# Cross-attention, a second attention and capacity-limited expert routing

A Trainium2 kernel in raw Bass, and a series of changes to it. Each change is traced through the code, then its result is given.

A prologue normalises `x`, projects the queries and splits them into bf16 high and low parts held in views of `kstack[1]`, from which `qstack[0]` and `q_dram` are filled. A pipeline of `B + 2` = 18 steps follows, each with `NCH` = 13 slots: step u projects keys and values of batch u, attends batch u - 1 and finishes the batch before it, with buffers chosen by `par`. The sync engine stacks key parts and reloads contexts, while the tensor, scalar and vector engines walk the same slots and GpSimd forms low parts of contexts and probabilities. After that, `ROUNDS` = 4 groups of two row tiles pass through the second attention and the experts, and the sync engine stores the rows of `out`. Everything is ordered by hand-written semaphores whose counts grow over the whole run.

## The inputs

The reference program's inputs, by name, type and shape:

~~~text
x: float32 [16, 64, 256]
ctx_1024: float32 [16, 1601, 256]
L0_xattn_Wq: float32 [256, 256]
L0_xattn_bq: float32 [256]
L0_xattn_Wk: float32 [256, 256]
L0_xattn_bk: float32 [256]
L0_xattn_Wv: float32 [256, 256]
L0_xattn_bv: float32 [256]
L0_xattn_Wo: float32 [256, 256]
L0_xattn_bo: float32 [256]
L0_attn_Wqkv: float32 [256, 768]
L0_attn_bqkv: float32 [768]
L0_attn_Wout: float32 [256, 256]
L0_attn_bout: float32 [256]
L0_ffn_wg: float32 [256, 8]
L0_ffn_W: float32 [8, 256, 256]
L0_ffn_b: float32 [8, 256]
~~~

## The kernel

This version passes the check below. Parts that the changes do not touch are left out, as marked.

~~~python
import numpy as np
import concourse.bass as bass
from concourse import mybir
from contextlib import ExitStack
P = 128
D = 256
KT = D // P
HEADS = 16
DH = D // HEADS
B = 16
SQ = 64
SK = 1601
NCH = -(-SK // P)
SKP = SK + SK % 2
LAST = SK - (NCH - 1) * P
HP = HEADS // 2
TILES = B * SQ // P
E = 8
CAP = B * SQ // E
EPS = 1e-5
VW = 66
OW = 65
NPAR = 4
NSB = 2
QSENT = 16 * 3 * 4
QFIRST = 16 * 3 * 4
HALF = TILES // 2
LANES = 2
ROUNDS = TILES // LANES
C_ID, C_TRI, C_MASK, C_J, C_DESC, C_ROPE = 0, 128, 256, 264, 266, 274
NCONST = C_ROPE + 2 * DH
NPIECE = -(-SK // 512)
KUNITS = KT * NPIECE
VUNITS = -(-NCH // 2)
NKV = KUNITS + VUNITS
FULL = SK // 512
MUNITS = 2 * (4 * FULL + 1)
NM = MUNITS + 2
KV_SLOTS = [[0, 1], [2, 3], [8, 9], [4, 5], [6], [10, 7], [], [11], [12], [13], [], [], [14]]
M_COUNT = [0, 0, 0, 3, 1, 2, 2, 4, 4, 3, 2, 2, 3]
M_SLOTS = [list(range(sum(M_COUNT[:k]), sum(M_COUNT[:k + 1]))) for k in range(NCH)]
PE_ORDER, PE_FIRST = '0mKm1mwWKm', 'K0RmmKm1wKWm'
DVE_ORDER, DVE_FIRST = 'mpammKmK', 'KmapmKKmm'
ACT_ORDER, ACT_FIRST = '0K1K', 'KR0K1K'
LOW_AT = [0, 0, 0, 4]
SHIFT_SLOT = 10
SHIFT_POS = [M_SLOTS[SHIFT_SLOT][0], NM - 1]
def max_unit(m):
    half, nth = divmod(m, 4 * FULL + 1)
    if nth < 4 * FULL:
        return [(0, 4 * half + nth // FULL, nth % FULL)]
    rest = SK - FULL * 512
    return [(j * rest, 4 * half + j, FULL) for j in range(4)]
def q_at(hp):
    return 2 * (hp % 4) + hp // 4
def front_pos(m):
    return m + (m >= SHIFT_POS[0])
KV_POS = {u: n for n, u in enumerate(u for slot in KV_SLOTS for u in slot)}
GPS_CHUNKS = [2, 4, 5, 6, 7, 8, 9, 10, 11, 12]
DVE_CHUNKS = [k for k in range(NCH) if k not in GPS_CHUNKS]
LAST_GPS = [0, 3, 6, 9]
LAST_DVE = [k for k in range(NCH) if k not in LAST_GPS]
def piece(n):
    return n * 512, min(512, SK - n * 512)
def keys_of(k):
    return k * P, (P if k < NCH - 1 else LAST)
ONES2 = float(np.array([0x3F803F80], np.uint32).view(np.float32)[0])
class Step:
    def __init__(self, i, u):
        self.i, self.u, self.par = i, u, u % 2
        self.front = i is not None or u < B
        self.attend = i is not None or 1 <= u <= B
        self.tail = i is not None or u >= 2
    def at(self, n, c):
        return n * self.u + c if self.i is None else self.i * (2 * n) + (n * self.u + c)
    def half(self, c):
        return self.u // 2 + c if self.i is None else self.i + (self.u // 2 + c)
def low_chunks(step, back):
    last = step.i is None and step.u - back == B - 1
    return (LAST_GPS, LAST_DVE) if last else (GPS_CHUNKS, DVE_CHUNKS)
def wait(eng, sem, step, n, c):
    if step.i is None and n * step.u + c <= 0:
        return
    assert n * step.u + c > 0
    eng.wait_ge(sem, step.at(n, c))
def run_steps(emit, last):
    for u in range(last):
        emit(Step(None, u))
def last_use(k, slots_now, slots_before):
    for j in range(k - 1, -1, -1):
        if slots_now[j] == slots_now[k]:
            return j
    n = len(slots_before)
    for j in range(n - 1, -1, -1):
        if slots_before[j] == slots_now[k]:
            return j - n
    raise ValueError(k)
S_BANK = [h % NSB for h in range(2 * NCH)]
P_SLOT = [[(k + par) % NPAR for k in range(NCH)] for par in range(2)]
S_PREV = [last_use(h, S_BANK, S_BANK) for h in range(2 * NCH)]
P_PREV = [[last_use(k, P_SLOT[par], P_SLOT[1 - par]) for k in range(NCH)] for par in range(2)]
def build(nc, x, ctxT, wqT, wkT, wvT, bqk, woT, wqkv, wout, brows, wg, weT, be, consts, ones2, out):
    f32, bf16 = mybir.dt.float32, mybir.dt.bfloat16
    ALU, ACT, AX = mybir.AluOpType, mybir.ActivationFunctionType, mybir.AxisListType
    ctx = ExitStack()
    with ctx:
        def sb(name, shape, dt=f32):
            return ctx.enter_context(nc.sbuf_tensor(name, shape, dt))
        def sem(name):
            return ctx.enter_context(nc.semaphore(name))
# ... lines 111 to 134 left out
        orec = sb("orec", [P, HP])
        w_f = [att_all[:, n * KT * D:(n + 1) * KT * D].rearrange("p (k n) -> p k n", k=KT) for n in range(2)]
        w_hi = [sb(f"w_hi{n}", [P, KT, D], bf16) for n in range(2)]
        w_lo = [sb(f"w_lo{n}", [P, KT, D], bf16) for n in range(2)]
        bcol = sb("bcol", [P, 2, KT])
        bq4 = sb("bq4", [P, KT])
        wq_sb = prob[0][:, 0:KT * D].rearrange("p (k n) -> p k n", k=KT)
        h0 = prob[1][:, :].rearrange("p (t n) -> p t n", n=D)
        h0T = [cbuf[1][:, k, 0:B * SQ] for k in range(KT)]
        qT = [prob[2], prob[3]]
        qbd_hi = kstack[1][:, 0:4, :].rearrange("p a n -> p (a n)")[:, 0:B * 2 * P]\
            .rearrange("p (b t c) -> p b t c", b=B, t=KT)
        qbd_lo = kstack[1][:, 4:8, :].rearrange("p a n -> p (a n)")[:, 0:B * 2 * P]\
            .rearrange("p (b t c) -> p b t c", b=B, t=KT)
        q_dram = nc.dram_tensor("q_stacked", [B, 96, HP, P], bf16, kind="Internal").ap()
        st0 = sb("st0", [P, TILES, 6])
        mv0 = sb("mv0", [P, TILES, 2])
        ve0 = sb("ve0", [P, TILES])
        rs0 = sb("rs0", [P, TILES])
        wo_sb = sb("wo_sb", [P, KT, D])
        wqkv_sb = sb("wqkv_sb", [P, KT, 3 * D])
        wqkv_low = sb("wqkv_low", [P, KT, 3 * D], bf16)
        wout_sb = sb("wout_sb", [P, KT, D])
        wg_sb = sb("wg_sb", [P, KT, E])
# ... lines 159 to 167 left out
        def carve(n):
            r = min(r for r in range(len(rooms)) if used[r] + n <= rooms[r].shape[1])
            used[r] += n
            return rooms[r][:, used[r] - n:used[r]]
# ... lines 172 to 184 left out
        def lane_tiles(name, shape):
            return [sb(f"{name}_{n}", shape) for n in lanes]
# ... lines 187 to 194 left out
        ps_kv = ctx.enter_context(nc.psum_tensor("ps_kv", [P, 2, 512], f32))
        ps_front = ctx.enter_context(nc.psum_tensor("ps_front", [P, 2, 512], f32))
        ps_score = ctx.enter_context(nc.psum_tensor("ps_score", [P, NSB, 512], f32))
        ps_out = ctx.enter_context(nc.psum_tensor("ps_out", [P, 2, 512], f32))
        f_bank = [[pair[:, n, :] for n in range(2)] for pair in (ps_kv, ps_front)]
        b_bank = [[pair[:, n, :] for n in range(2)] for pair in (ps_score, ps_out)]
        ld_ones, ld_ones2, qT_rdy, qbd_hi_rdy = (sem(n) for n in ("ld_ones", "ld_ones2", "qT_rdy", "qbd_hi_rdy"))
        ld_x, ld_x2, ld_c, ld_w, ld_wq, ld_b, ld_t, ld_e = (
            sem(n) for n in ("ld_x", "ld_x2", "ld_c", "ld_w", "ld_wq", "ld_b", "ld_t", "ld_e"))
        ones_set, chain0, var0_rdy, rs0_rdy = (sem(n) for n in ("ones_set", "chain0", "var0_rdy", "rs0_rdy"))
        fills_set = sem("fills_set")
        h0_rdy, h0T_ps, h0T_rdy, q_ps, qbd_lo_rdy, q_sent, w_rdy = (
            sem(n) for n in ("h0_rdy", "h0T_ps", "h0T_rdy", "q_ps", "qbd_lo_rdy", "q_sent", "w_rdy"))
        c_loaded = [sem("c_loaded0"), sem("c_loaded1")]
        q_loaded = sem("q_loaded")
        k_stacked = [sem(f"k_stacked{hp}") for hp in range(HP)]
# ... lines 211 to 233 left out
        def added(p, n):
            return p * E + n
        def values(eng, p, back=0):
            due = [p * LANES + (n + 1 - back * LANES) for n in lanes]
            return due if isinstance(p, int) else [eng.snap(value) for value in due]
        def rounds(eng, emit):
            emit(0, values(eng, 0), None)
            with eng.Fori(1, ROUNDS) as p:
                emit(p, values(eng, p), values(eng, p, 1))
            emit(ROUNDS, None, values(eng, ROUNDS, 1))
        block = ctx.enter_context(nc.Block())
        def high(a):
            return a.bitcast(bf16)[:, 1::2]
        def kv_bank(step, u):
            return ps_kv[:, (KV_POS[u] + NKV * step.par) % 2, :]
        def c_high(par, k, n0, n):
            return cbuf[par][:, k, :].bitcast(bf16)[:, 2 * n0 + 1:2 * (n0 + n):2]
        def p_high(slot, c0, n):
            return prob[slot][:, :].bitcast(bf16)[:, 2 * c0 + 1:2 * (c0 + n):2]
        @block.sync
        def _(sp):
            sp.dma_start(x_all[:, 0:HALF * D].rearrange("p (t d) -> p t d", t=HALF),
                         x.rearrange("(t p) d -> p t d", p=P)[:, 0:HALF, :]).then_inc(ld_x, 16)
            sp.dma_start(wq_sb, wqT.rearrange("(k p) n -> p k n", p=P)).then_inc(ld_wq, 16)
            sp.dma_start(cbuf[0][:, :, :], ctxT[0].rearrange("(k p) n -> p k n", p=P)).then_inc(c_loaded[0], 16)
            def steps(step):
                par = step.par
                nxt = step.at(1, 2)
                wait(sp, score_done, step, 2 * NCH, -2 * NCH)
                if step.u:
                    sp.dma_start(qstack[par][0:96, :, :], q_dram[step.u]).then_inc(q_loaded, 16)
                for t in range(KT):
                    wait(sp, kv_free, step, NKV, KV_POS[NPIECE * (t + 1) - 1] + 1)
                    for r in range(4):
                        for g, src in enumerate((khigh, klow, khigh)):
                            sp.dma_start(kstack[par][32 * g:32 * g + 32, 4 * t + r, 0:SK],
                                         src[32 * r:32 * r + 32, t, 0:SK]).then_inc(k_stacked[4 * t + r], 16)
                if step.u == 0:
                    sp.wait_ge(q_sent, QSENT)
                    sp.dma_start(kstack[1][96:98, :, :].rearrange("p a n -> p (a n)").bitcast(f32), ones2)\
                        .then_inc(ld_ones2, 16)
                if step.i is not None or step.u + 2 < B:
                    wait(sp, kv_done, step, NKV, NKV)
                    src = ctxT[nxt] if step.i is None else ctxT[bass.ds(nxt, 1)][0]
                    sp.dma_start(cbuf[par][:, :, :], src.rearrange("(k p) n -> p k n", p=P))\
                        .then_inc(c_loaded[par], 16)
            sp.dma_start(kstack[0][96:98, :, :].rearrange("p a n -> p (a n)").bitcast(f32), ones2).then_inc(ld_ones, 16)
            sp.wait_ge(q_ps, 4)
            sp.dma_start(cbuf[1][:, :, :], ctxT[1].rearrange("(k p) n -> p k n", p=P)).then_inc(c_loaded[1], 16)
            for g, parts in enumerate((qbd_hi, qbd_hi, qbd_lo)):
                sp.wait_ge(qbd_lo_rdy if g == 2 else qbd_hi_rdy, KT)
                for r in range(4):
                    sp.dma_start(qstack[0][32 * g:32 * g + 32, 2 * r:2 * r + 2, :], parts[32 * r:32 * r + 32, 0, :, :])\
                        .then_inc(q_loaded, 16)
            run_steps(steps, B)
            sp.wait_ge(kv_done, NKV * B)
            for k in range(KT):
                sp.dma_start(we_sb[k].rearrange("p (e n) -> p e n", e=E),
                             weT.rearrange("e (k p) n -> k p e n", p=P)[k]).then_inc(ev["out"] if k else ld_e, 16)
            with sp.Fori(0, ROUNDS) as p:
                due = values(sp, p)
                for n in lanes:
                    row = sp.snap(p * (LANES * P) + n * P)
                    sp.wait_ge(ev["y"], due[n])
                    sp.wait_ge(ld_x, 16)
                    sp.wait_ge(ld_x2, 16)
                    sp.dma_start(out[bass.ds(row, P), :], b_y[n]).then_inc(ev["out"], 16)
            sp.wait_ge(ev["out"], 16 * TILES + 16)
        @block.gpsimd
        def _(pool):
            nc.gpsimd.memset(ones_f[:, :], 1.0).then_inc(ones_set, 1)
            nc.gpsimd.memset(half_neg[:, :], -0.5).then_inc(ones_set, 1)
            pool.wait_ge(ones_set, 2)
            for half in range(2):
                cols = slice(HALF * half, HALF * half + HALF)
                pool.wait_ge(var0_rdy, half + 1)
                nc.gpsimd.tensor_tensor(rs0[:, cols], ve0[:, cols], half_neg[:, cols], ALU.pow).then_inc(rs0_rdy, 1)
            pool.wait_ge(h0_rdy, TILES)
            def low_context(par, quarter):
                k, (a, n) = quarter // 2, ((0, 801), (801, 800))[quarter % 2]
                nc.gpsimd.tensor_tensor(clow[par][:, k, a:a + n], cbuf[par][:, k, a:a + n], c_high(par, k, a, n),
                                        ALU.subtract).then_inc(clow_done, 1)
            pool.wait_ge(c_loaded[0], 16)
            for quarter in range(4):
                low_context(0, quarter)
            pool.dma_start(wo_sb[:, :, :], woT.rearrange("(k p) n -> p k n", p=P)).then_inc(ld_t, 16)
            pool.dma_start(wqkv_sb[:, :, :], wqkv.rearrange("(k p) n -> p k n", p=P)).then_inc(ld_t, 16)
            pool.dma_start(wout_sb[:, :, :], wout.rearrange("(k p) n -> p k n", p=P)).then_inc(ld_t, 16)
            pool.dma_start(wg_sb[:, :, :], wg.rearrange("(k p) n -> p k n", p=P)).then_inc(ld_t, 16)
            pool.dma_start(be_sb[:, :], be).then_inc(ld_t, 16)
            pool.dma_start(brow[:, :, :].rearrange("p a n -> p (a n)"), brows.partition_broadcast(P)).then_inc(ld_t, 16)
            pool.wait_ge(ld_t, 16 * 6)
            for k in range(KT):
                nc.gpsimd.tensor_tensor(wqkv_low[:, k, :], wqkv_sb[:, k, :], high(wqkv_sb[:, k, :]), ALU.subtract)\
                    .then_inc(wqkv_rdy, 1)
            def steps(step):
                par = step.par
                if step.i is not None or step.u + 1 < B:
                    pool.wait_ge(c_loaded[1 - par], ctx_value(step))
                    wait(pool, kv_done, step, NKV, 0)
                    for quarter in range(4):
                        if LOW_AT[quarter] == 0 or not step.attend:
                            low_context(1 - par, quarter)
                if step.attend:
                    b = 1 - par
                    for nth, k in enumerate(low_chunks(step, 1)[0]):
                        if step.i is not None or step.u + 1 < B:
                            for quarter in range(4):
                                if nth and LOW_AT[quarter] == nth:
                                    low_context(1 - par, quarter)
                        _, n = keys_of(k)
                        slot = P_SLOT[b][k]
                        wait(pool, exp_done, step, 2 * NCH, 2 * k + 2 - 2 * NCH)
                        wait(pool, pv_done, step, NCH, P_PREV[b][k] + 1 - NCH)
                        nc.gpsimd.tensor_tensor(plow[slot][0:n, :], prob[slot][0:n, :], p_high(slot, 0, HP * P)[0:n],
                                                ALU.subtract).then_inc(plow_gps, 1)
            def ctx_value(step):
                loads = 16 * ((step.u + 1) // 2 + 1)
                return loads if step.i is None else step.i * 16 + loads
            run_steps(steps, B + 2)
            def inverse_roots(a, due):
                for n in lanes:
                    pool.wait_ge(ev["var" + a], due[n])
                    nc.gpsimd.tensor_tensor(rs[a][n][:, :], ve[a][n][:, :], half_neg[:, 0:1], ALU.pow)\
                        .then_inc(ev["rs" + a], 1)
            def low_rows(a, low, rows, high_rows, due):
                for n in lanes:
                    pool.wait_ge(ev[f"h{a}H"], due[n])
                    nc.gpsimd.tensor_tensor(flat3(low[n]), flat3(rows[n]), flat3(high_rows[n]), ALU.subtract)\
                        .then_inc(ev[f"h{a}L"], 1)
            def emit(p, front, back):
                if front:
                    for dst, src, row, done in ((f_rows, att_all, 0, "att_b"), (f_x, x_all, 1, "xb")):
                        for n in lanes:
                            if back:
                                pool.wait_ge(ev["h1T_ps" if row == 0 else "res"], back[n])
                            col = p * (LANES * D) + n * D
                            rows = src[:, col:col + D] if isinstance(p, int) else src[:, bass.ds(pool.snap(col), D)]
                            nc.gpsimd.tensor_tensor(dst[n], rows, brow[:, row, :], ALU.add).then_inc(ev[done], 1)
                if back:
                    inverse_roots("2", back)
                if front:
                    inverse_roots("1", front)
                if back:
                    low_rows("2", b_low, b_T, b_high, back)
                if front:
                    low_rows("1", f_low, f_T, f_high, front)
                    if back is None:
                        pool.wait_ge(ld_e, 16)
                        pool.wait_ge(ev["out"], 16)
                        for k in range(KT):
                            for a in range(0, E * D, 4 * D):
                                w = we_sb[k][:, a:a + 4 * D]
                                nc.gpsimd.tensor_tensor(we_low[k][:, a:a + 4 * D], w, high(w), ALU.subtract)\
                                    .then_inc(we_rdy, 1)
                    for n in lanes:
                        pool.wait_ge(ev["x1"], front[n])
                        if back:
                            pool.wait_ge(ev["x2"], back[n])
                        nc.gpsimd.tensor_tensor(b_res[n], f_x[n], brow[:, 5, :], ALU.add).then_inc(ev["res"], 1)
            pool.wait_ge(att_done, 2 * B)
            rounds(pool, emit)
        @block.tensor
        def _(pe):
            pe.wait_ge(ld_c, 16)
            for t in range(TILES):
                pe.wait_ge(h0_rdy, t + 1)
                if t >= 2:
                    pe.wait_ge(h0T_rdy, t - 1)
                for k in range(KT):
                    mm = nc.tensor.transpose(ps_front[:, t % 2, k * P:(k + 1) * P],
                                             h0[:, t % 4, k * P:(k + 1) * P], ident)
                mm.then_inc(h0T_ps, 1)
            pe.wait_ge(ld_wq, 16)
            for half in range(2):
                pe.wait_ge(h0T_rdy, HALF * (half + 1))
                for o in range(KT):
                    for k, hT in enumerate(h0T):
                        mm = nc.tensor.matmul(ps_score[:, half, :] if o == 0 else ps_out[:, half, :],
                                              wq_sb[:, k, o * P:(o + 1) * P], hT[:, half * 512:half * 512 + 512],
                                              start=(k == 0), stop=(k == KT - 1))
                    mm.then_inc(q_ps, 1)
            pe.wait_ge(w_rdy, 4)
            def project(step, u):
# ... lines 418 to 437 left out
                mm.then_inc(kv_done, 1)
            def max_scores(step, m):
                par = step.par
                ps = ps_front[:, front_pos(m) % 2, :]
                bank_free(step, front_pos(m))
                if m == 0:
                    wait(pe, q_loaded, step, 16, QFIRST)
                for at, hp, n in max_unit(m):
                    n0, nn = piece(n)
                    if n == 0:
                        wait(pe, k_stacked[hp], step, 48, 48)
                    mm = nc.tensor.matmul(ps[:, at:at + nn], qstack[par][0:96, q_at(hp), :],
                                          kstack[par][0:96, hp, n0:n0 + nn], start=True, stop=True)
                mm.then_inc(m_done, 1)
            def bank_free(step, pos, back=0):
                pos, back = (pos - 2, back) if pos >= 2 else (pos - 2 + NM, back + 1)
                if pos in SHIFT_POS:
                    wait(pe, shift_copied, step, 2, SHIFT_POS.index(pos) + 1 - 2 * back)
                else:
                    wait(pe, m_free, step, MUNITS, pos - (pos > SHIFT_POS[0]) + 1 - MUNITS * back)
            def shift_rows(step, half, back):
                wait(pe, shift_ready, step, 2, half + 1 - 2 * back)
                bank_free(step, SHIFT_POS[half], back)
                for j in range(4):
                    mm = nc.tensor.matmul(ps_front[96:98, SHIFT_POS[half] % 2, j * P:(j + 1) * P],
                                          mparts[:, 4 * half + j, :], ident_bf[:, :], start=True, stop=True,
                                          tile_position=(0, 96))
                mm.then_inc(shift_done, 1)
# ... lines 466 to 500 left out
            def steps(step):
                def weigh_part(k, half):
                    if k >= 2 and step.attend:
                        weigh(step, k - 2, 1, half)
                    if k < 2 and step.tail:
                        weigh(step, NCH - 2 + k, 2, half)
                for k in range(NCH):
                    ms = list(M_SLOTS[k]) if step.front else []
                    kv = list(KV_SLOTS[k]) if step.front else []
                    if k == 0 and step.front:
                        pe.wait_ge(c_loaded[step.par], step.half(1) * 16)
                        wait(pe, clow_done, step, 4, 4)
                    if k == 0 and step.i is None and step.u == 1:
                        pe.wait_ge(fills_set, 2)
                        pe.wait_ge(ld_ones, 16)
                    if k == 0 and step.u == 2:
                        pe.wait_ge(ld_ones2, 16)
                    if k == SHIFT_SLOT and step.front:
                        shift_rows(step, 0, 0)
                    for what in PE_FIRST if k == 0 else PE_ORDER:
                        if what == "m" and ms:
                            max_scores(step, ms.pop(0))
                        if what == "K" and kv:
                            project(step, kv.pop(0))
                        if what == "R" and step.attend:
                            shift_rows(step, 1, 1)
                        if what in "01" and step.attend:
                            score_half(step, 2 * k + int(what))
                        if what in "wW":
                            weigh_part(k, "wW".index(what))
            run_steps(steps, B + 2)
            def transposes(dst, src, need, done, value):
                pe.wait_ge(ev[need], value)
                for j in range(src.shape[1] // P):
                    mm = nc.tensor.transpose(dst[:, j * P:(j + 1) * P], src[:, j * P:(j + 1) * P], ident)
                mm.then_inc(ev[done], 1)
            def product(dst, lhsT, rhs, done):
                for k in range(KT):
                    mm = nc.tensor.matmul(dst, lhsT[:, k, :], rhs(k), start=(k == 0), stop=(k == KT - 1))
                mm.then_inc(done, 1)
            def product3(dst, rows_high, rows_low, w, w_low, done, low_event, value):
                for k in range(KT):
                    for part, rhs in enumerate((high(w(k)), w_low(k))):
                        nc.tensor.matmul(dst, rows_high[:, k, :], rhs, start=(k == 0 and part == 0), stop=False)
                pe.wait_ge(ev[low_event], value)
                for k in range(KT):
                    mm = nc.tensor.matmul(dst, rows_low[:, k, :], high(w(k)), start=False, stop=(k == KT - 1))
                mm.then_inc(done, 1)
            def experts(n, pair, value):
                if pair == 0:
                    pe.wait_ge(ev["h2H"], value)
                cols = slice(2 * pair * D, 2 * (pair + 1) * D)
                product3(b_bank[n][pair % 2], b_high[n], b_low[n], lambda k: we_sb[k][:, cols],
                         lambda k: we_low[k][:, cols], e_ps[pair], "h2L", value)
# ... lines 555 to 557 left out
            pe.wait_ge(wqkv_rdy, KT)
            pe.wait_ge(ones_set, 2)
            def emit(p, front, back):
                for n in lanes if back else ():
# ... lines 562 to 634 left out
        def _(act):
            act.dma_start(cst[:, :], consts).then_inc(ld_c, 16)
            act.dma_start(x_all[:, HALF * D:TILES * D].rearrange("p (t d) -> p t d", t=HALF),
                          x.rearrange("(t p) d -> p t d", p=P)[:, HALF:TILES, :]).then_inc(ld_x2, 16)
            act.dma_start(bcol[:, :, :], bqk).then_inc(ld_b, 16)
            act.dma_start(w_f[0][:, :, :], wkT.rearrange("(k p) n -> p k n", p=P)).then_inc(ld_w, 16)
            act.dma_start(w_f[1][:, :, :], wvT.rearrange("(k p) n -> p k n", p=P)).then_inc(ld_w, 16)
            for t in range(TILES):
                act.wait_ge(h0T_ps, t + 1)
                for k, hT in enumerate(h0T):
                    cp = nc.scalar.copy(hT[:, t * P:(t + 1) * P], ps_front[:, t % 2, k * P:(k + 1) * P])
                cp.then_inc(h0T_rdy, 1)
            act.wait_ge(ld_w, 32)
            for n in range(2):
                nc.scalar.copy(w_hi[n][:, :, :], w_f[n][:, :, :]).then_inc(w_rdy, 1)
            for half in range(2):
                for o in range(KT):
                    act.wait_ge(qT_rdy, KT * half + o + 1)
                    for j in range(2):
                        cp = nc.scalar.activation(
                            qbd_hi[:, half * HALF * 2:(half + 1) * HALF * 2, o, j * SQ:(j + 1) * SQ],
                            qT[o][:, half * 512:half * 512 + 512].rearrange("p (b q) -> p b q", q=SQ), ACT.Copy,
                            scale=jmask[:, j:j + 1])
                    cp.then_inc(qbd_hi_rdy, 1)
            def send_q(n):
                g, r = divmod(n, 4)
                parts = qbd_lo if g == 2 else qbd_hi
                act.wait_ge(qbd_lo_rdy if g == 2 else qbd_hi_rdy, 2 * KT)
                act.dma_start(q_dram[:, 32 * g:32 * g + 32, 2 * r:2 * r + 2, :].rearrange("b q t c -> q b (t c)"),
                              parts[32 * r:32 * r + 32, :, :, :].rearrange("q b t c -> q b (t c)")).then_inc(q_sent, 16)
            def high_part(step, u):
                par = step.par
                wait(act, kv_done, step, NKV, KV_POS[u] + 1)
                if u < KUNITS:
                    t, n = divmod(u, NPIECE)
                    n0, nn = piece(n)
                    if n == 0:
                        for r in range(4):
                            wait(act, k_stacked[4 * t + r], step, 48, 0)
                    nc.scalar.activation(khigh[:, t, n0:n0 + nn], kv_bank(step, u)[:, 0:nn], ACT.Identity,
                                         bias=bcol[:, 1, t:t + 1]).then_inc(high_done, 1)
                else:
                    c0 = 2 * (u - KUNITS)
                    nch = min(2, NCH - c0)
                    rows = P if c0 + nch < NCH else LAST
                    if u == KUNITS:
                        wait(act, pv_done, step, NCH, -NCH)
                    nc.scalar.copy(vstack[par][0:rows, c0:c0 + nch, :, 0:32],
                                   kv_bank(step, u)[0:rows, 0:nch * D].rearrange("p (c h d) -> p c h d", c=nch, h=HP))\
                        .then_inc(high_done, 1)
            def exponentials(step, h):
                k, e = divmod(h, 2)
                b = 1 - step.par
                _, nn = keys_of(k)
                slot = P_SLOT[b][k]
                wait(act, score_done, step, 2 * NCH, h + 1 - 2 * NCH)
                if e == 0:
                    wait(act, pv_done, step, NCH, P_PREV[b][k] + 1 - NCH)
                nc.scalar.activation(prob[slot][0:nn, e * 512:e * 512 + 512], ps_score[0:nn, S_BANK[h], :], ACT.Exp)\
                    .then_inc(exp_done, 1)
            def copy_shift(step, half, back):
                wait(act, shift_done, step, 2, half + 1 - 2 * back)
                nc.scalar.copy(qstack[(step.par + back) % 2][96:98, half::2, :],
                               ps_front[96:98, SHIFT_POS[half] % 2, :].rearrange("p (h c) -> p h c", h=4))\
                    .then_inc(shift_copied, 1)
            def steps(step):
                for k in range(NCH):
                    kv = list(KV_SLOTS[k]) if step.front else []
                    if k == SHIFT_SLOT and step.front:
                        copy_shift(step, 0, 0)
                    if k == 2 and step.tail:
                        wait(act, pv_done, step, NCH, -NCH)
                        nc.scalar.copy(osb2[:, :, :], ps_out[:, :, 0:4 * OW]).then_inc(out_copied, 1)
                    if step.u == 0 and 1 <= k <= 6:
                        send_q(2 * k - 2)
                        send_q(2 * k - 1)
                    for what in ACT_FIRST if k == 0 else ACT_ORDER:
                        if what == "K" and kv:
                            high_part(step, kv.pop(0))
                        if what == "R" and step.attend:
                            copy_shift(step, 1, 1)
                        if what in "01" and step.attend:
                            exponentials(step, 2 * k + int(what))
            run_steps(steps, B + 2)
            def evacuate(dst, src, need, done, value):
                act.wait_ge(ev[need], value)
                nc.scalar.copy(dst, src).then_inc(ev[done], 1)
            def transposed(rows, src, name, due, high_rows=None):
                for n in lanes:
                    evacuate(flat3(rows[n]), src[n][:, 0:D], name + "T_ps", name + "T", due[n])
                    if high_rows:
                        nc.scalar.copy(flat3(high_rows[n]), src[n][:, 0:D]).then_inc(ev[name + "H"], 1)
            def emit(p, front, back):
                if back:
                    transposed(b_T, [a[0] for a in b_bank], "att2", back)
                if front:
                    transposed(f_T, [a[0] for a in f_bank], "att", front)
                if back:
                    transposed(b_T, [a[0] for a in b_bank], "h2", back, b_high)
                if front:
                    transposed(f_T, [a[0] for a in f_bank], "h1", front, f_high)
                for n in lanes if back else ():
                    act.wait_ge(ev["lneg"], back[n])
                    nc.scalar.activation(ex[n][:, :], lg[n][:, :], ACT.Exp, bias=lneg[n][:, :],
                                         accum_out=lsum[n][:, :])\
                        .then_inc(ev["ex"], 1)
                for n in lanes if front else ():
                    evacuate(flat3(qkT[n]), f_bank[n][0], "rT_ps", "rT", front[n])
                for n in lanes if back else ():
                    evacuate(wT[n][:, :], weights_T(n), "wT_ps", "wT", back[n])
                for n in lanes if front else ():
                    for g in range(2):
                        act.wait_ge(ev[f"sub{g}"], front[n])
                        e = nc.scalar.activation(sc[n][:, g, :], sc[n][:, g, :], ACT.Exp)
                    e.then_inc(ev["exp"], 1)
                for n in lanes if front else ():
                    for g in range(2):
                        act.wait_ge(ev[f"pT_ps{g}"], front[n])
                        cp = nc.scalar.copy(flat3(pT[n])[:, g * 512:(g + 1) * 512], f_bank[n][g])
                    cp.then_inc(ev["pT"], 1)
            rounds(act, emit)
        @block.vector
        def _(dve):
            count = [0]
            def link(ins):
                count[0] += 1
                ins.then_inc(chain0, 1)
                dve.wait_ge(chain0, count[0])
            for p in range(2):
                nc.vector.memset(vstack[p][:, :, :, 64:66], 1.0).then_inc(fills_set, 1)
            dve.wait_ge(ld_b, 16)
            nc.vector.tensor_scalar_mul(bq4[:, :], bcol[:, 0, :], DH ** -0.5)
            dve.wait_ge(ld_c, 16)
            nc.vector.tensor_copy(ident_bf[:, :], ident)
            for half, loaded in enumerate((ld_x, ld_x2)):
                tiles = range(HALF * half, HALF * half + HALF)
                dve.wait_ge(loaded, 16)
                for t in tiles:
                    st = nc.vector.bn_stats(st0[:, t, :], x_all[:, t * D:(t + 1) * D])
                link(st)
                for t in tiles:
                    ag = nc.vector.bn_aggr(mv0[:, t, :], st0[:, t, :])
                link(ag)
                cols = slice(HALF * half, HALF * half + HALF)
                nc.vector.tensor_scalar_add(ve0[:, cols], mv0[:, cols, 1], EPS).then_inc(var0_rdy, 1)
            for half in range(2):
                tiles = range(HALF * half, HALF * half + HALF)
                dve.wait_ge(rs0_rdy, half + 1)
                for t in tiles:
                    if t >= 4:
                        dve.wait_ge(h0T_ps, t - 3)
                    nc.vector.tensor_scalar(h0[:, t % 4, :], x_all[:, t * D:(t + 1) * D], mv0[:, t, 0:1],
                                            rs0[:, t:t + 1], ALU.subtract, ALU.mult).then_inc(h0_rdy, 1)
            dve.wait_ge(w_rdy, 2)
            for n in range(2):
                nc.vector.tensor_tensor(w_lo[n][:, :, :], w_f[n][:, :, :], w_hi[n][:, :, :], ALU.subtract)\
                    .then_inc(w_rdy, 1)
            for half in range(2):
                cols = slice(half * 512, half * 512 + 512)
                for o in range(KT):
                    dve.wait_ge(q_ps, KT * half + o + 1)
                    nc.vector.tensor_scalar(qT[o][:, cols], (ps_score if o == 0 else ps_out)[:, half, :], DH ** -0.5,
                                            bq4[:, o:o + 1], ALU.mult, ALU.add).then_inc(qT_rdy, 1)
                for o in range(KT):
                    dve.wait_ge(qT_rdy, KT * half + o + 1)
                    dve.wait_ge(qbd_hi_rdy, KT * half + o + 1)
                    for j in range(2):
                        part = (slice(None), slice(half * HALF * 2, (half + 1) * HALF * 2), o, slice(j * SQ, (j + 1) * SQ))
# ... lines 803 to 806 left out
            def low_prob(step, k):
                b = 1 - step.par
                _, nn = keys_of(k)
                slot = P_SLOT[b][k]
                wait(dve, exp_done, step, 2 * NCH, 2 * k + 2 - 2 * NCH)
                wait(dve, pv_done, step, NCH, P_PREV[b][k] + 1 - NCH)
                nc.vector.tensor_tensor(plow[slot][0:nn, :], prob[slot][0:nn, :], p_high(slot, 0, HP * P)[0:nn],
                                        ALU.subtract).then_inc(plow_dve, 1)
            def low_part(step, u):
                par = step.par
                wait(dve, high_done, step, NKV, KV_POS[u] + 1)
                if u < KUNITS:
# ... lines 819 to 823 left out
                    nc.vector.scalar_tensor_tensor(klow[:, t, n0:n0 + nn], kv_bank(step, u)[:, 0:nn], bcol[:, 1, t:t + 1],
                                                   khigh[:, t, n0:n0 + nn], ALU.add, ALU.subtract).then_inc(kv_free, 1)
                else:
                    c0 = 2 * (u - KUNITS)
# ... lines 828 to 854 left out
            def attended(step):
                wait(dve, out_copied, step, 1, -1)
                nc.vector.reciprocal(orec[:, :], osb[:, :, 64])
                nc.vector.tensor_tensor(osum[:, :, :], osb[:, :, 0:32], osb[:, :, 32:64], ALU.add).then_inc(out_summed, 1)
                wait(dve, out_summed, step, 1, -1)
                col = step.half(-1) * D
# ... lines 861 to 868 left out
            def steps(step):
                for k in range(NCH):
                    ms = list(M_SLOTS[k]) if step.front else []
                    kv = list(KV_SLOTS[k]) if step.front else []
                    for what in DVE_FIRST if k == 0 else DVE_ORDER:
                        if what == "m" and ms:
                            maximum(step, ms.pop(0))
                        if what == "K" and kv:
                            low_part(step, kv.pop(0))
                        if what == "p" and step.attend and k >= 1 and k - 1 in low_chunks(step, 1)[1]:
                            low_prob(step, k - 1)
                        if what == "a" and k == 3 and step.tail:
                            attended(step)
                if step.attend and NCH - 1 in low_chunks(step, 1)[1]:
                    low_prob(step, NCH - 1)
            run_steps(steps, B + 2)
            def tt(out_, a, b, op, done, value, need=()):
                for name in need:
                    dve.wait_ge(ev[name], value)
                nc.vector.tensor_tensor(out_, a, b, op).then_inc(ev[done], 1)
            def moments(n, a, x_rows, value):
                dve.wait_ge(ev["x" + a], value)
                nc.vector.bn_stats(stats[a][n][:, :], x_rows).then_inc(ev["stats" + a], 1)
                dve.wait_ge(ev["stats" + a], value)
                nc.vector.tensor_copy(spare[n][:, :], x_rows[:, 0:1])
                nc.vector.bn_aggr(mv[a][n][:, :], stats[a][n][:, :]).then_inc(ev["agg" + a], 1)
                dve.wait_ge(ev["agg" + a], value)
                nc.vector.tensor_scalar_add(ve[a][n][:, :], mv[a][n][:, 1:2], EPS).then_inc(ev["var" + a], 1)
            def normalised(n, a, x_rows, dst, value):
                dve.wait_ge(ev["rs" + a], value)
                nc.vector.tensor_scalar(dst, x_rows, mv[a][n][:, 0:1], rs[a][n][:, :], ALU.subtract, ALU.mult)\
                    .then_inc(ev["h" + a], 1)
            heads = lambda a: a.rearrange("p (h d) -> p h d", d=DH)
            by_key = lambda a: a.rearrange("p (h k) -> p h k", h=8)
            def route(due):
# ... lines 904 to 917 left out
                for n in lanes:
                    dve.wait_ge(ev["first"], due[n])
                    nc.vector.tensor_scalar(mask[n][:, :], desc, first[n][:, :], None, ALU.is_equal).then_inc(ev["mask"], 1)
            def count(n, due):
                tt(before[(n + 1) % LANES][:, :], before[n][:, :], mask[n][:, :], ALU.add, "before", due[n],
                   ("mask", "before"))
            def weights(n, due):
                dve.wait_ge(ev["ex"], due)
                nc.vector.reciprocal(gate[n][:, :], lsum[n][:, :]).then_inc(ev["gate"], 1)
                dve.wait_ge(ev["loc_ps"], due)
                nc.vector.scalar_tensor_tensor(keep[n][:, :], locations(n), float(CAP), mask[n][:, :], ALU.is_lt,
                                               ALU.mult).then_inc(ev["keep"], 1)
                dve.wait_ge(ev["keep"], due)
                dve.wait_ge(ev["gate"], due)
                nc.vector.tensor_scalar(wgt[n][:, :], keep[n][:, :], gate[n][:, :], None, ALU.mult).then_inc(ev["wgt"], 1)
# ... lines 933 to 1034 left out
_INS = ["x", "ctxT", "wqT", "wkT", "wvT", "bqk", "woT", "wqkv", "wout", "brows", "wg", "weT", "be", "consts", "ones2"]
# ... lines 1036 to 1049 left out
def kernel(**inputs):
# ... lines 1051 to 1070 left out
    for name in _INS:
        v = _np.ascontiguousarray(arrays[name])
        ins[f"in_{name}"] = v
        args.append(nc.dram_tensor(f"in_{name}", v.shape, _mybir.dt.from_np(v.dtype), kind="ExternalInput").ap())
    args.append(nc.dram_tensor("out_0", (B * SQ, D), _mybir.dt.float32, kind="ExternalOutput").ap())
# ... lines 1076 to 1079 left out
~~~

## The check

Each version is built for the chip and then run in the instruction-level simulator with its race detector on. The run must end, and the outputs must be finite and agree with the reference within bounds. A version can fail by a data race (a PSUM bank conflict among them), a semaphore race, a deadlock, NaN or inf, wrong values, a read of memory that it has not written, or a refusal by the build. The simulator fills memory that was never written with NaN and refuses most reads of bytes that still belong to an earlier tile.

## Change 1, to the kernel above

~~~diff
--- before.py
+++ after.py
@@ -198,7 +198,7 @@
         ps_out = ctx.enter_context(nc.psum_tensor("ps_out", [P, 2, 512], f32))
         f_bank = [[pair[:, n, :] for n in range(2)] for pair in (ps_kv, ps_front)]
         b_bank = [[pair[:, n, :] for n in range(2)] for pair in (ps_score, ps_out)]
-        ld_ones, ld_ones2, qT_rdy, qbd_hi_rdy = (sem(n) for n in ("ld_ones", "ld_ones2", "qT_rdy", "qbd_hi_rdy"))
+        ld_ones, qT_rdy, qbd_hi_rdy = (sem(n) for n in ("ld_ones", "qT_rdy", "qbd_hi_rdy"))
         ld_x, ld_x2, ld_c, ld_w, ld_wq, ld_b, ld_t, ld_e = (
             sem(n) for n in ("ld_x", "ld_x2", "ld_c", "ld_w", "ld_wq", "ld_b", "ld_t", "ld_e"))
         ones_set, chain0, var0_rdy, rs0_rdy = (sem(n) for n in ("ones_set", "chain0", "var0_rdy", "rs0_rdy"))
@@ -260,6 +260,10 @@
                 par = step.par
                 nxt = step.at(1, 2)
                 wait(sp, score_done, step, 2 * NCH, -2 * NCH)
+                if step.u == 1:
+                    sp.wait_ge(q_sent, QSENT)
+                    sp.dma_start(kstack[1][96:98, :, :].rearrange("p a n -> p (a n)").bitcast(f32), ones2)\
+                        .then_inc(ld_ones, 16)
                 if step.u:
                     sp.dma_start(qstack[par][0:96, :, :], q_dram[step.u]).then_inc(q_loaded, 16)
                 for t in range(KT):
@@ -268,10 +272,6 @@
                         for g, src in enumerate((khigh, klow, khigh)):
                             sp.dma_start(kstack[par][32 * g:32 * g + 32, 4 * t + r, 0:SK],
                                          src[32 * r:32 * r + 32, t, 0:SK]).then_inc(k_stacked[4 * t + r], 16)
-                if step.u == 0:
-                    sp.wait_ge(q_sent, QSENT)
-                    sp.dma_start(kstack[1][96:98, :, :].rearrange("p a n -> p (a n)").bitcast(f32), ones2)\
-                        .then_inc(ld_ones2, 16)
                 if step.i is not None or step.u + 2 < B:
                     wait(sp, kv_done, step, NKV, NKV)
                     src = ctxT[nxt] if step.i is None else ctxT[bass.ds(nxt, 1)][0]
@@ -512,9 +512,7 @@
                         wait(pe, clow_done, step, 4, 4)
                     if k == 0 and step.i is None and step.u == 1:
                         pe.wait_ge(fills_set, 2)
-                        pe.wait_ge(ld_ones, 16)
-                    if k == 0 and step.u == 2:
-                        pe.wait_ge(ld_ones2, 16)
+                        pe.wait_ge(ld_ones, 32)
                     if k == SHIFT_SLOT and step.front:
                         shift_rows(step, 0, 0)
                     for what in PE_FIRST if k == 0 else PE_ORDER:
@@ -705,9 +703,8 @@
                     if k == 2 and step.tail:
                         wait(act, pv_done, step, NCH, -NCH)
                         nc.scalar.copy(osb2[:, :, :], ps_out[:, :, 0:4 * OW]).then_inc(out_copied, 1)
-                    if step.u == 0 and 1 <= k <= 6:
-                        send_q(2 * k - 2)
-                        send_q(2 * k - 1)
+                    if step.u == 0 and k:
+                        send_q(k - 1)
                     for what in ACT_FIRST if k == 0 else ACT_ORDER:
                         if what == "K" and kv:
                             high_part(step, kv.pop(0))
~~~

The `kstack[1][96:98]` load moves to the start of step 1 and shares `ld_ones`, awaited once at 32, and `send_q` runs once per slot from 1 to 12. Two things are to be checked: whether `q_sent` can reach `QSENT` without work behind the `ld_ones` wait, and whether `kstack[1][96:98]` is overwritten only after every read of `qbd_hi` and `qbd_lo` there.

`send_q(k - 1)` runs for k = 1 to 12, so twelve DMAs add 12 * 16 = 192, which is `QSENT`. In step 0 the scalar engine waits on `kv_done` up to 15, on `shift_done` at slot 10, and inside `send_q` on `qbd_hi_rdy` or `qbd_lo_rdy` at 4. The projections and `shift_rows(step, 0, 0)` behind those counts are the tensor engine's step 0, while `pe.wait_ge(ld_ones, 32)` stands at slot 0 of step 1. `sp` leaves step 0 on that step's `kv_free` and `kv_done`. There is no circle, and 32 needs both loads.

`qbd_hi` and `qbd_lo` span every partition of `kstack[1]`, rows 96 and 97 included. The twelve `send_q` reads are complete when `sp.wait_ge(q_sent, QSENT)` passes, directly before the overwrite. The twelve loads into `qstack[0]` are complete too: `sp` has passed `kv_done` at 15, unit 14 sits in slot 12, and `max_scores` for m = 0 in slot 3 waited for `q_loaded` at 192. The same `q_sent` wait also precedes the read of `q_dram[1]`.

Verdict: it passes the check.

Result: the version passed the check.

## Change 2, on top of change 1

~~~diff
--- before.py
+++ after.py
@@ -138,6 +138,8 @@
         w_lo = [sb(f"w_lo{n}", [P, KT, D], bf16) for n in range(2)]
         bcol = sb("bcol", [P, 2, KT])
         bq4 = sb("bq4", [P, KT])
+        qscale = sb("qscale", [P, 2])
+        qbias = sb("qbias", [P, 2, KT])
         wq_sb = prob[0][:, 0:KT * D].rearrange("p (k n) -> p k n", k=KT)
         h0 = prob[1][:, :].rearrange("p (t n) -> p t n", n=D)
         h0T = [cbuf[1][:, k, 0:B * SQ] for k in range(KT)]
@@ -149,7 +151,6 @@
         q_dram = nc.dram_tensor("q_stacked", [B, 96, HP, P], bf16, kind="Internal").ap()
         st0 = sb("st0", [P, TILES, 6])
         mv0 = sb("mv0", [P, TILES, 2])
-        ve0 = sb("ve0", [P, TILES])
         rs0 = sb("rs0", [P, TILES])
         wo_sb = sb("wo_sb", [P, KT, D])
         wqkv_sb = sb("wqkv_sb", [P, KT, 3 * D])
@@ -198,10 +199,10 @@
         ps_out = ctx.enter_context(nc.psum_tensor("ps_out", [P, 2, 512], f32))
         f_bank = [[pair[:, n, :] for n in range(2)] for pair in (ps_kv, ps_front)]
         b_bank = [[pair[:, n, :] for n in range(2)] for pair in (ps_score, ps_out)]
-        ld_ones, qT_rdy, qbd_hi_rdy = (sem(n) for n in ("ld_ones", "qT_rdy", "qbd_hi_rdy"))
+        ld_ones, qconst_rdy, qT_rdy, qbd_hi_rdy = (sem(n) for n in ("ld_ones", "qconst_rdy", "qT_rdy", "qbd_hi_rdy"))
         ld_x, ld_x2, ld_c, ld_w, ld_wq, ld_b, ld_t, ld_e = (
             sem(n) for n in ("ld_x", "ld_x2", "ld_c", "ld_w", "ld_wq", "ld_b", "ld_t", "ld_e"))
-        ones_set, chain0, var0_rdy, rs0_rdy = (sem(n) for n in ("ones_set", "chain0", "var0_rdy", "rs0_rdy"))
+        ones_set, chain0 = sem("ones_set"), sem("chain0")
         fills_set = sem("fills_set")
         h0_rdy, h0T_ps, h0T_rdy, q_ps, qbd_lo_rdy, q_sent, w_rdy = (
             sem(n) for n in ("h0_rdy", "h0T_ps", "h0T_rdy", "q_ps", "qbd_lo_rdy", "q_sent", "w_rdy"))
@@ -303,11 +304,6 @@
         def _(pool):
             nc.gpsimd.memset(ones_f[:, :], 1.0).then_inc(ones_set, 1)
             nc.gpsimd.memset(half_neg[:, :], -0.5).then_inc(ones_set, 1)
-            pool.wait_ge(ones_set, 2)
-            for half in range(2):
-                cols = slice(HALF * half, HALF * half + HALF)
-                pool.wait_ge(var0_rdy, half + 1)
-                nc.gpsimd.tensor_tensor(rs0[:, cols], ve0[:, cols], half_neg[:, cols], ALU.pow).then_inc(rs0_rdy, 1)
             pool.wait_ge(h0_rdy, TILES)
             def low_context(par, quarter):
                 k, (a, n) = quarter // 2, ((0, 801), (801, 800))[quarter % 2]
@@ -645,14 +641,15 @@
             act.wait_ge(ld_w, 32)
             for n in range(2):
                 nc.scalar.copy(w_hi[n][:, :, :], w_f[n][:, :, :]).then_inc(w_rdy, 1)
+            act.wait_ge(qconst_rdy, 3)
             for half in range(2):
                 for o in range(KT):
-                    act.wait_ge(qT_rdy, KT * half + o + 1)
+                    act.wait_ge(q_ps, KT * half + o + 1)
                     for j in range(2):
                         cp = nc.scalar.activation(
                             qbd_hi[:, half * HALF * 2:(half + 1) * HALF * 2, o, j * SQ:(j + 1) * SQ],
-                            qT[o][:, half * 512:half * 512 + 512].rearrange("p (b q) -> p b q", q=SQ), ACT.Copy,
-                            scale=jmask[:, j:j + 1])
+                            (ps_score if o == 0 else ps_out)[:, half, :].rearrange("p (b q) -> p b q", q=SQ),
+                            ACT.Identity, scale=qscale[:, j:j + 1], bias=qbias[:, j, o:o + 1])
                     cp.then_inc(qbd_hi_rdy, 1)
             def send_q(n):
                 g, r = divmod(n, 4)
@@ -760,9 +757,13 @@
             for p in range(2):
                 nc.vector.memset(vstack[p][:, :, :, 64:66], 1.0).then_inc(fills_set, 1)
             dve.wait_ge(ld_b, 16)
-            nc.vector.tensor_scalar_mul(bq4[:, :], bcol[:, 0, :], DH ** -0.5)
+            nc.vector.tensor_scalar_mul(bq4[:, :], bcol[:, 0, :], DH ** -0.5).then_inc(qconst_rdy, 1)
             dve.wait_ge(ld_c, 16)
             nc.vector.tensor_copy(ident_bf[:, :], ident)
+            nc.vector.tensor_scalar_mul(qscale[:, :], jmask, DH ** -0.5).then_inc(qconst_rdy, 1)
+            dve.wait_ge(qconst_rdy, 2)
+            nc.vector.tensor_tensor(qbias[:, :, :], bq4[:, :].unsqueeze(1).to_broadcast([P, 2, KT]),
+                                    jmask.unsqueeze(2).to_broadcast([P, 2, KT]), ALU.mult).then_inc(qconst_rdy, 1)
             for half, loaded in enumerate((ld_x, ld_x2)):
                 tiles = range(HALF * half, HALF * half + HALF)
                 dve.wait_ge(loaded, 16)
@@ -773,10 +774,7 @@
                     ag = nc.vector.bn_aggr(mv0[:, t, :], st0[:, t, :])
                 link(ag)
                 cols = slice(HALF * half, HALF * half + HALF)
-                nc.vector.tensor_scalar_add(ve0[:, cols], mv0[:, cols, 1], EPS).then_inc(var0_rdy, 1)
-            for half in range(2):
-                tiles = range(HALF * half, HALF * half + HALF)
-                dve.wait_ge(rs0_rdy, half + 1)
+                link(nc.vector.tensor_scalar(rs0[:, cols], mv0[:, cols, 1], EPS, -0.5, ALU.add, ALU.mult))
                 for t in tiles:
                     if t >= 4:
                         dve.wait_ge(h0T_ps, t - 3)
~~~

`qbd_hi` is now computed straight from PSUM with `qscale` and `qbias`, and `rs0` is computed on the vector engine instead of GpSimd. Two things are to be checked: whether ScalarE's reads of `ps_score` and `ps_out` are ordered against every other access to those banks, and whether `rs0` holds the inverse square root of variance plus `EPS` when `h0` is formed.

The scalar engine's activation now reads `(ps_score if o == 0 else ps_out)[:, half, :]` after `act.wait_ge(q_ps, KT * half + o + 1)`. The vector engine's `tensor_scalar` that forms `qT[o]` reads the same slice after the same wait, `dve.wait_ge(q_ps, KT * half + o + 1)`. The old wait on `qT_rdy` put the scalar engine behind that read; it is gone. `qconst_rdy` at 3 covers only constants formed before the layer norm.

For `half` = 0 and `o` = 0 both engines may therefore read `ps_score[:, 0, :]` once `q_ps` reaches 1, over all 128 partitions of one 2 KiB bank. The Trainium skill's page "PSUM — Partial Sum Buffer" states that two engines on one bank and quadrant collide, two reads included. Nothing orders the pair: a data race.

`rs0` holds a second fault. `ALU.add, ALU.mult` with `EPS, -0.5` yields -0.5 * (variance + `EPS`), where the removed line used `ALU.pow`. `link` orders it before `h0`, so the values are simply wrong; they are compared only after the run, which the bank conflict in the prologue precedes.

Verdict: it fails with a data race.

Result: the version failed with a data race.

~~~text
PsumBankConflict: PSUM bank conflict (core 0): Activation READ(ps_score) and the earlier DVE READ(ps_score) both use PSUM bank 4, partitions 0-31, and nothing orders them: the earlier instruction is DVE instruction #35 and engine Activation is only synchronized with DVE instructions through #32. Two engines may not access one 2048-byte PSUM bank within the same 32-partition quadrant at the same time, reads included and whether or not their bytes overlap (here partitions 0-127 on DVE and 0-127 on Activation): the bank is one single-ported RAM per partition and the hardware does not arbitrate. On trn2 the NEFF runs to completion and NRT reports TRAINIUM_NC_ERROR_TYPE_PSUM_COLLISION (NRT_EXEC_COMPLETED_WITH_ERR, code 1004), a colliding read can return corrupted data and a colliding Activation or DVE write is mostly dropped; measured for every pairing of a PE write, an Activation read or write and a DVE read or write in one block, clean across quadrants and across banks. Order the two with a semaphore wait, or put them on different banks. (neuron-cc's scheduler fences such pairs, in a pass concourse does not run; Tile serializes the accesses to each PSUM bank.)
[cut]
~~~

## Change 3, on top of change 1

~~~diff
--- before.py
+++ after.py
@@ -238,7 +238,7 @@
             return due if isinstance(p, int) else [eng.snap(value) for value in due]
         def rounds(eng, emit):
             emit(0, values(eng, 0), None)
-            with eng.Fori(1, ROUNDS) as p:
+            for p in range(1, ROUNDS):
                 emit(p, values(eng, p), values(eng, p, 1))
             emit(ROUNDS, None, values(eng, ROUNDS, 1))
         block = ctx.enter_context(nc.Block())
@@ -290,14 +290,14 @@
             for k in range(KT):
                 sp.dma_start(we_sb[k].rearrange("p (e n) -> p e n", e=E),
                              weT.rearrange("e (k p) n -> k p e n", p=P)[k]).then_inc(ev["out"] if k else ld_e, 16)
-            with sp.Fori(0, ROUNDS) as p:
+            for p in range(ROUNDS):
                 due = values(sp, p)
                 for n in lanes:
-                    row = sp.snap(p * (LANES * P) + n * P)
+                    row = p * (LANES * P) + n * P
                     sp.wait_ge(ev["y"], due[n])
                     sp.wait_ge(ld_x, 16)
                     sp.wait_ge(ld_x2, 16)
-                    sp.dma_start(out[bass.ds(row, P), :], b_y[n]).then_inc(ev["out"], 16)
+                    sp.dma_start(out[row:row + P, :], b_y[n]).then_inc(ev["out"], 16)
             sp.wait_ge(ev["out"], 16 * TILES + 16)
         @block.gpsimd
         def _(pool):
~~~

The hardware loops in `rounds` and in the sync engine's output store become Python loops, and the store slices `out` with plain integers. Two things are to be checked: whether every `emit` body forms the same slices and semaphore values from an integer `p`, and whether each store of `b_y[n]` waits for its own `ev["y"]` value and covers its own rows of `out`.

`values` tests `isinstance(p, int)` and then returns `p * LANES + (n + 1 - back * LANES)` unsnapped. With `LANES` = 2 and p = 1, 2, 3 the front values are 3 to 8 and the back values 1 to 6, the numbers the registers held. `emit(0, ...)` and `emit(ROUNDS, ...)` already pass integers to the same bodies. GpSimd's body takes `src[:, col:col + D]` for an integer; its last `col` is 3 * 512 + 256 = 1792, ending at 2048 = `TILES * D`. The scalar engine's body never uses `p`, and `back is None` still holds only in the first call. In the printed bodies the slices and counts are the same; the tensor and vector bodies, partly left out, already take integers in those two calls.

In the store loop p = 0 to 3 and n = 0, 1 give `due[n]` = 1 to 8, and `sp.wait_ge(ev["y"], due[n])` stands before its own DMA. `row` is 256 * p + 128 * n, so `out[row:row + P, :]` covers 0 to 1023 once, the whole of `(B * SQ, D)`. Eight stores add 128 to `ev["out"]`, and the `we_sb[1]` load adds 16, which meets the final 144.

Verdict: it passes the check.

Result: the version passed the check.

## Change 4, on top of change 1

~~~diff
--- before.py
+++ after.py
@@ -252,20 +252,16 @@
             return prob[slot][:, :].bitcast(bf16)[:, 2 * c0 + 1:2 * (c0 + n):2]
         @block.sync
         def _(sp):
-            sp.dma_start(x_all[:, 0:HALF * D].rearrange("p (t d) -> p t d", t=HALF),
-                         x.rearrange("(t p) d -> p t d", p=P)[:, 0:HALF, :]).then_inc(ld_x, 16)
+            sp.dma_start(x_all[:, :].rearrange("p (t d) -> p t d", t=TILES),
+                         x.rearrange("(t p) d -> p t d", p=P)).then_inc(ld_x, 16)
             sp.dma_start(wq_sb, wqT.rearrange("(k p) n -> p k n", p=P)).then_inc(ld_wq, 16)
             sp.dma_start(cbuf[0][:, :, :], ctxT[0].rearrange("(k p) n -> p k n", p=P)).then_inc(c_loaded[0], 16)
             def steps(step):
                 par = step.par
-                nxt = step.at(1, 2)
+                now, nxt = step.at(1, 0), step.at(1, 2)
                 wait(sp, score_done, step, 2 * NCH, -2 * NCH)
-                if step.u == 1:
-                    sp.wait_ge(q_sent, QSENT)
-                    sp.dma_start(kstack[1][96:98, :, :].rearrange("p a n -> p (a n)").bitcast(f32), ones2)\
-                        .then_inc(ld_ones, 16)
-                if step.u:
-                    sp.dma_start(qstack[par][0:96, :, :], q_dram[step.u]).then_inc(q_loaded, 16)
+                src = q_dram[bass.ds(now, 1)] if step.i is not None else q_dram[step.u:step.u + 1]
+                sp.dma_start(qstack[par][0:96, :, :], src[0]).then_inc(q_loaded, 16)
                 for t in range(KT):
                     wait(sp, kv_free, step, NKV, KV_POS[NPIECE * (t + 1) - 1] + 1)
                     for r in range(4):
~~~

The sync engine now loads all of `x_all` at once, loads `qstack` from `q_dram` in every step including the first, and no longer loads `ones2` into `kstack[1]`. Two things are to be checked: whether every read of `q_dram` follows the `send_q` writes it depends on, and whether `ld_ones` reaches the 32 that the tensor engine awaits.

`q_dram` is written by `send_q` on the scalar engine during step 0, counted on `q_sent`. The diff removes `sp.wait_ge(q_sent, QSENT)` and reads `q_dram[0:1]` in step 0, so no printed wait orders any read behind those writes. That is one fault. `ld_ones` keeps only the `kstack[0]` load and stops at 16, while the tensor engine awaits 32 in step 1. That is another, a deadlock.

Both lie behind the prologue; a third stands at its very start. The sync engine's first DMA now writes all of `x_all`, `TILES` = 8 tiles, counted on `ld_x`. The scalar engine's second DMA still writes `x_all[:, HALF * D:TILES * D]`, counted on `ld_x2`, and waits on nothing. Tiles 4 to 7 are written twice from two queues. The Trainium skill's page "DMA: Bandwidth & Descriptors" leaves only a completion semaphore to order such transfers, and neither engine waits on the other's before its own write.

The two writes are a data race. Both copy the same rows of `x` to the same place; the race detector still refuses it.

Verdict: it fails with a data race.

Result: the version failed with a data race.

~~~text
RaceCondition: Single-core race (core 0)
WRITE(x_all) without proper synchronization with prior op WRITE(x_all) that updates ld_x to 16, but this WRITE only waited on ld_x >= 0. Both are SDMA packets (numbered per (queue, engine) ring, over the whole run, in the order their producers registered them): prior is packets on HWDGE queue of SP (qSPDynamicHW) engines 0,1,2,3,4,5,6,7,8,9,10,11,12,13,14,15 (#0 on engine 0); current is packets on HWDGE queue of Activation (qActDynamicHW) engines 0,1,2,3,4,5,6,7,8,9,10,11,12,13,14,15 (#1 on engine 0): different DMA queues, and nothing but a waited semaphore orders packets across queues. Remedy [cut]
[cut]
~~~
